# A change to a kernel

A Trainium2 kernel in raw Bass. Each change is traced through the code before it is run; then its result is given, and at the end why.

## The inputs

From the reference program:

~~~python
kernel_name = 'mk_xattn_ffn_d1_seqx_r8_2a81ad'
~~~

The reference program's inputs, by name, type and shape:

~~~text
x: float32 [128, 64, 128]
ctx_1024: float32 [128, 64, 128]
L0_xattn_Wq: float32 [128, 128]
L0_xattn_bq: float32 [128]
L0_xattn_Wk: float32 [128, 128]
L0_xattn_bk: float32 [128]
L0_xattn_Wv: float32 [128, 128]
L0_xattn_bv: float32 [128]
L0_ffn_W_router: float32 [8, 128]
L0_ffn_b_router: float32 [8]
L0_ffn_experts_inter: float32 [8, 128, 512]
L0_ffn_experts_out: float32 [8, 512, 128]
~~~

## The kernel

This version passes the check below. Parts that the changes do not touch are left out, as marked.

~~~python
import concourse.bass as bass
from concourse import mybir
from contextlib import ExitStack
F32 = mybir.dt.float32
F32R = mybir.dt.float32r
BF16 = mybir.dt.bfloat16
I32 = mybir.dt.int32
U32 = mybir.dt.uint32
ALU = mybir.AluOpType
ACT = mybir.ActivationFunctionType
AX = mybir.AxisListType
P = 128
BATCHES, SEQ, D = 128, 64, 128
HEADS, HD = 16, 8
EXPERTS, INNER, TOP_K = 8, 512, 2
TOKENS = BATCHES * SEQ
CAPACITY = -(-TOKENS * 5 // (EXPERTS * 4))
TILES = TOKENS // P
G = 4
CHUNKS = TILES // G
TOK = G * P
SLOTS = EXPERTS * CAPACITY
SLOT_TILES = CAPACITY // P
ROW_GATE, ROW_TOKEN, ROW = D, D + EXPERTS, D + EXPERTS + 8
NO_SLOT = 16384
LN_EPS, L2_EPS = 1e-5, 1e-12
RING = 4
ROWS_RING = 8
PLACES_RING = 4
IT = INNER // P
UNITS = [(0, 1), (1, 1)] + [(c, 2) for c in range(2, CHUNKS, 2)]
LAST = len(UNITS) - 1
DUO = 2 * G
PAIR = 2
GROUPS = SLOT_TILES // PAIR
ALL_GROUPS = EXPERTS * GROUPS
PG = PAIR * P
STEPS = range(-1, CHUNKS + 3)
def valid(chunk):
    return 0 <= chunk < CHUNKS
def after(engine, sem, number):
    if number >= 0:
        engine.wait_ge(sem, number + 1)
def unit_of(chunk):
    return chunk if chunk < 2 else chunk // 2 + 1
def scatters(u):
    return UNITS[u][1] * G * TOP_K
def may_be_full(u):
    return UNITS[u][0] * TOK * TOP_K >= SLOTS
def first_half(s):
    return next((u for u, (first, number) in enumerate(UNITS) if first + number + 1 == s), None)
def second_half(s):
    return first_half(s - 1)
def tiles(u):
    first, number = UNITS[u]
    return slice(first % 2 * G, first % 2 * G + number * G)
class Local:
    def __init__(self, engine, sem):
        self.engine, self.sem, self.count, self.named = engine, sem, 0, {}
    def add(self, instruction, name=None):
        instruction.then_inc(self.sem, 1)
        self.count += 1
        self.named[name] = self.count
    def wait(self, name=None):
        self.engine.wait_ge(self.sem, self.named[name] if name else self.count)
def build(nc, x, ctx_t, wq_t, bq, wkv_t, bkv, wr_t, br, w_in, w_out, out, slots):
    with ExitStack() as stack:
        def sb(name, shape, dt=F32):
            return stack.enter_context(nc.sbuf_tensor(name, shape, dt))
        def sem(name):
            return stack.enter_context(nc.semaphore(name))
# ... lines 72 to 86 left out
        before = sb("before", [P, P], BF16)
        ones = sb("ones", [P, P], BF16)
        iota8 = sb("iota8", [P, EXPERTS])
        slot_no = sb("slot_no", [P, SLOT_TILES])
        token_no = sb("token_no", [P, TILES], I32)
        zeros = sb("zeros", [P, D])
        x_sb = sb("x_sb", [P, RING, G, D])
        ct_sb = sb("ct_sb", [P, RING, TOK])
        rows = sb("rows", [P, ROWS_RING, G, ROW])
        xn = sb("xn", [P, 2, G, D])
        xnt = sb("xnt", [P, TOK])
        qt = sb("qt", [P, 2, TOK])
        kvb = sb("kvb", [P, 2, G, 2, D])
        sq = sb("sq", [P, G, 2, D])
# ... lines 101 to 103 left out
        state = sb("state", [P, 2, G, D])
        x1t = sb("x1t", [P, TOK])
        sums = sb("sums", [P, 2, 2, G, 6])
        mean_var = sb("mean_var", [P, 2, 2, G, 2])
        std = sb("std", [P, 2, G])
        inv = sb("inv", [P, ROWS_RING, 2, G])
        shift = sb("shift", [P, 2, G])
        scaled = sb("scaled", [P, DUO, EXPERTS])
# ... lines 112 to 123 left out
        earlier = sb("earlier", [P, 2, EXPERTS], BF16)
# ... lines 125 to 127 left out
        place_f = sb("place_f", [P, DUO, TOP_K])
        fewest = sb("fewest", [1, LAST + 1], I32)
        place_no = sb("place_no", [P, PLACES_RING, DUO * TOP_K], I32)
        wi_sb = sb("wi_sb", [P, 2, INNER])
        wo_sb = sb("wo_sb", [P, 2, IT * D])
        wi_hi = sb("wi_hi", [P, 2, INNER], F32R)
        wi_lo = sb("wi_lo", [P, 2, INNER], F32R)
        wo_hi = sb("wo_hi", [P, 2, IT * D], F32R)
        wo_lo = sb("wo_lo", [P, 2, IT * D], F32R)
        xg = sb("xg", [P, 2, SLOT_TILES, ROW])
        gate = sb("gate", [P, 2, SLOT_TILES])
        filled = sb("filled", [P, EXPERTS, SLOT_TILES], U32)
        token = sb("token", [P, EXPERTS, SLOT_TILES], I32)
        xgt_hi = sb("xgt_hi", [P, 2, PG], F32R)
        xgt_lo = sb("xgt_lo", [P, 2, PG], F32R)
        hid_hi = sb("hid_hi", [P, 2, IT * PG], F32R)
        hid_lo = sb("hid_lo", [P, 2, IT * PG], F32R)
        yt = sb("yt", [P, 2, PG])
        y_sb = sb("y_sb", [P, 2, SLOT_TILES, D])
        ps0, ps1, ps2, ps3 = [stack.enter_context(nc.psum_tensor(f"ps{i}", [P, 1024], F32)) for i in range(4)]
        ps_kv = ps0[:, :].rearrange("p (g a d) -> p g a d", g=G, a=2)
# ... lines 149 to 155 left out
        def turned(t):
            e, g = t // GROUPS, t % GROUPS
            u = e * (GROUPS + 1) + g + (g >= 2)
            return ps2[:, 512 * (u % 2):512 * (u % 2) + PG]
        def centred(e):
            return ps0[:, 0:INNER] if e == 0 else ps2[:, 0:INNER]
        small_loaded = sem("small_loaded")
        kv_consts_loaded = sem("kv_consts_loaded")
        bias_loaded = sem("bias_loaded")
        consts_made = sem("consts_made")
        x_loaded = [sem(f"x_loaded{b}") for b in range(RING)]
        ct_loaded = [sem(f"ct_loaded{b}") for b in range(RING)]
        rows_sent = [sem(f"rows_sent{u}") for u in range(LAST + 1)]
        x1_stored = [sem(f"x1_stored{b}") for b in range(ROWS_RING)]
        dummies_stored = sem("dummies_stored")
        x_normed, x_turned, xnt_made = map(sem, ("x_normed", "x_turned", "xnt_made"))
        kv_projected, q_projected, qt_made = map(sem, ("kv_projected", "q_projected", "qt_made"))
        kv_copied, kv_squared, kv_rooted, norms_ready, kn_made = map(
            sem, ("kv_copied", "kv_squared", "kv_rooted", "norms_ready", "kn_made"))
        bias_ready, wr_turned, wr_ready = map(sem, ("bias_ready", "wr_turned", "wr_ready"))
        state_summed, state_made, attended, x1_made = map(
            sem, ("state_summed", "state_made", "attended", "x1_made"))
        x1_turned, x1t_made, logits_ready = map(sem, ("x1_turned", "x1t_made", "logits_ready"))
        var_ready, std_ready, scales_ready = map(sem, ("var_ready", "std_ready", "scales_ready"))
        shift_ready, exp_ready, routed_ready, earlier_ready, rank_ready, rank_taken, place_ready = map(
            sem, ("shift_ready", "exp_ready", "routed_ready", "earlier_ready", "rank_ready", "rank_taken", "place_ready"))
        last_summed, last_counted, all_summed, slots_ready = map(
            sem, ("last_summed", "last_counted", "all_summed", "slots_ready"))
        pads_cleared = sem("pads_cleared")
        dve_order = sem("dve_order")
        pool_order = sem("pool_order")
        weights_loaded = [sem(f"weights_loaded{b}") for b in range(2)]
        xg_begun = [sem(f"xg_begun{b}") for b in range(2)]
        xg_loaded = [sem(f"xg_loaded{b}") for b in range(2)]
        wi_centred, weights_high, weights_low = map(sem, ("wi_centred", "weights_high", "weights_low"))
        gates_made = sem("gates_made")
        rows_added = [sem(f"rows_added{b}") for b in range(2)]
        group_turned, xgt_high, xgt_low, up_done, hid_high, hid_low = map(
            sem, ("group_turned", "xgt_high", "xgt_low", "up_done", "hid_high", "hid_low"))
        yt_made, y_turned, down_done, y_made = map(sem, ("yt_made", "y_turned", "down_done", "y_made"))
        x_c = x.rearrange("(c g p) d -> c p g d", g=G, p=P)
        out_c = out[0:TOKENS, :].rearrange("(c g p) d -> c p g d", g=G, p=P)
        slots_e = slots.rearrange("(e j p) r -> e p j r", e=EXPERTS, p=P)
        def norms_of(s):
            return slice(0 if valid(s + 1) else 1, 2 if valid(s - 2) else 1)
        block = stack.enter_context(nc.Block())
        @block.sync
        def _(sp):
            def load(c):
                if not valid(c):
                    return
                if c >= RING:
                    after(sp, x1_made, c - RING)
                    after(sp, kv_projected, c - RING)
                sp.dma_start(ct_sb[:, c % RING, :], ctx_t[:, c * TOK:(c + 1) * TOK]).then_inc(ct_loaded[c % RING], 16)
                sp.dma_start(x_sb[:, c % RING], x_c[c]).then_inc(x_loaded[c % RING], 16)
            def store(c):
                if not valid(c):
                    return
                after(sp, x1_made, c)
                sp.dma_start(out_c[c], rows[:, c % ROWS_RING, :, 0:D]).then_inc(x1_stored[c % ROWS_RING], 16)
            def load_weights(e):
                par = e % 2
                sp.dma_start(wi_sb[:, par, :], w_in[e]).then_inc(weights_loaded[par], 16)
                sp.dma_start(wo_sb[:, par, :].rearrange("p (t h) -> p t h", t=IT),
                             w_out[e].rearrange("(t p) h -> p t h", p=P)).then_inc(weights_loaded[par], 16)
            def load_slots(e):
                par = e % 2
                sp.dma_start(xg[:, par, 0:PAIR, :], slots_e[e][:, 0:PAIR, :]).then_inc(xg_begun[par], 16)
                sp.dma_start(xg[:, par, PAIR:SLOT_TILES, :], slots_e[e][:, PAIR:SLOT_TILES, :]) \
                    .then_inc(xg_loaded[par], 16)
            sp.dma_start(wkv_sb[:, :], wkv_t).then_inc(kv_consts_loaded, 16)
            sp.dma_start(ct_sb[:, 0, :], ctx_t[:, 0:TOK]).then_inc(ct_loaded[0], 16)
            sp.dma_start(bkv_sb[:, :], bkv.rearrange("(a d) -> a d", a=1).broadcast_to([P, 2 * D])) \
                .then_inc(bias_loaded, 16)
            sp.dma_start(br_sb[:, :], br.rearrange("(a d) -> a d", a=1).broadcast_to([P, EXPERTS])) \
                .then_inc(small_loaded, 16)
            for s in STEPS:
                load(s + 2)
                store(s - 1)
                if s == 2:
                    sp.wait_ge(pads_cleared, 1)
                    sp.dma_start(out[TOKENS:TOKENS + P, :], zeros[:, :]).then_inc(dummies_stored, 16)
                    for e in range(2):
                        load_weights(e)
            sp.wait_ge(slots_ready, 1)
            load_slots(0)
            sp.wait_ge(xg_loaded[0], 16)
            load_slots(1)
            for e in range(2, EXPERTS):
                sp.wait_ge(weights_low, 2 * (e - 2) + 2)
                load_weights(e)
                after(sp, group_turned, (e - 2) * GROUPS + GROUPS - 1)
                after(sp, gates_made, e - 2)
                load_slots(e)
        @block.gpsimd
        def _(pool):
            order = Local(pool, pool_order)
            order.add(pool.memset(ident[:, :], 0.0))
            order.add(pool.memset(centre[:, :], -1.0 / D))
            order.add(pool.memset(head_mask[:, :], 1.0))
            order.add(pool.memset(before[:, :], 1.0))
            pool.memset(ones[:, :], 1.0)
            pool.memset(eps_sb[:, :], LN_EPS)
            order.wait()
            order.add(pool.affine_select(out=ident[:, :], in_=ident[:, :], compare_op=ALU.not_equal, fill=1.0,
                                         base=0, pattern=[[-1, P]], channel_multiplier=1))
            pool.affine_select(out=centre[:, :], in_=centre[:, :], compare_op=ALU.not_equal, fill=1.0 - 1.0 / D,
                               base=0, pattern=[[-1, P]], channel_multiplier=1)
            order.add(pool.affine_select(out=head_mask[:, :], in_=head_mask[:, :], compare_op=ALU.is_ge, fill=0.0,
                                         base=0, pattern=[[-HD, HEADS], [0, HD]], channel_multiplier=1))
            order.wait()
            pool.affine_select(out=head_mask[:, :], in_=head_mask[:, :], compare_op=ALU.is_ge, fill=0.0,
                               base=HD - 1, pattern=[[HD, HEADS], [0, HD]], channel_multiplier=-1)
            pool.affine_select(out=before[:, :], in_=before[:, :], compare_op=ALU.is_gt, fill=0.0,
                               base=0, pattern=[[1, P]], channel_multiplier=-1)
            pool.drain().then_inc(consts_made, 2)
            pool.iota(iota8[:, :], pattern=[[1, EXPERTS]], base=0, channel_multiplier=0,
                      allow_small_or_imprecise_dtypes=True)
            pool.iota(slot_no[:, :], pattern=[[P, SLOT_TILES]], base=0, channel_multiplier=1,
                      allow_small_or_imprecise_dtypes=True)
            pool.iota(token_no[:, :], pattern=[[P, TILES]], base=0, channel_multiplier=1)
            pool.iota(token[:, :, :], pattern=[[0, EXPERTS], [0, SLOT_TILES]], base=TOKENS, channel_multiplier=1)
            pool.memset(zeros[:, :], 0.0)
            pool.memset(rows[:, :, :, ROW_TOKEN + 1:ROW], 0.0)
            pool.drain().then_inc(pads_cleared, 1)
            def keep_pace(u, pair):
                c = sum(UNITS[u]) + 1
                if pair == 1 and valid(c):
                    after(pool, x1_made, c)
                if pair == 2 and valid(c + 2):
                    after(pool, q_projected, c + 2)
                if pair == 3 and valid(c + 3):
                    after(pool, kv_projected, c + 3)
                if pair == 4 and valid(c + 1):
                    after(pool, attended, c + 1)
                if pair == 5 and valid(c + 2):
                    after(pool, state_summed, c + 2)
                if pair == 6:
                    if valid(c + 3):
                        after(pool, q_projected, c + 3)
                    elif valid(c + 1):
                        after(pool, x1_made, c + 1)
                if pair == 7:
                    if valid(c + 4):
                        after(pool, kv_projected, c + 4)
                    elif valid(c + 2):
                        after(pool, x1_made, c + 2)
            def scatter(u):
                first, number = UNITS[u]
                for j in range(scatters(u)):
                    c = first + j // (G * TOP_K)
                    if j % 2 == 0:
                        keep_pace(u, j // 2)
                    pool.indirect_dma_start(
                        slots[:, :], bass.IndirectOffsetOnAxis(ap=place_no[:, u % PLACES_RING, j:j + 1], axis=0),
                        rows[:, c % ROWS_RING, j // TOP_K % G, :], None, bounds_check=SLOTS - 1, oob_is_err=False,
                    ).then_inc(rows_sent[u], 16)
            for u in range(LAST + 1):
                if not may_be_full(u):
                    after(pool, place_ready, u)
                    scatter(u)
                elif u < LAST:
                    after(pool, place_ready, u)
                    least = pool.value_load(fewest[0:1, u:u + 1])
                    with pool.If(least < CAPACITY):
                        scatter(u)
                        pool.wait_ge(rows_sent[u], 16 * scatters(u))
                else:
                    for w in range(LAST + 1):
                        if not may_be_full(w):
                            pool.wait_ge(rows_sent[w], 16 * scatters(w))
                    pool.wait_ge(last_counted, 1)
                    least = pool.value_load(fewest[0:1, u:u + 1])
                    with pool.If(least < CAPACITY):
                        after(pool, place_ready, u)
                        scatter(u)
                        pool.wait_ge(rows_sent[u], 16 * scatters(u))
                        pool.sem_inc(slots_ready, 1)
                    with pool.Else():
                        pool.sem_inc(slots_ready, 1)
            for b in range(ROWS_RING):
                pool.wait_ge(x1_stored[b], 16 * (CHUNKS // ROWS_RING))
            pool.wait_ge(dummies_stored, 16)
            for e in range(EXPERTS):
                after(pool, gates_made, e)
                if e > 0:
                    pool.wait_ge(rows_added[(e - 1) % 2], 16 * SLOT_TILES * ((e - 1) // 2 + 1))
                for j in range(SLOT_TILES):
                    if j % PAIR == 0:
                        after(pool, y_made, e * GROUPS + j // PAIR)
                    pool.indirect_dma_start(
                        out[:, :], bass.IndirectOffsetOnAxis(ap=token[:, e, j:j + 1], axis=0),
                        y_sb[:, e % 2, j, :], None, compute_op=ALU.add,
                    ).then_inc(rows_added[e % 2], 16)
            for b in range(2):
                pool.wait_ge(rows_added[b], 16 * SLOT_TILES * (EXPERTS // 2))
        @block.scalar
        def _(act):
            act.dma_start(x_sb[:, 0], x_c[0]).then_inc(x_loaded[0], 16)
            act.dma_start(wq_sb[:, :], wq_t).then_inc(small_loaded, 16)
            act.dma_start(bq_sb[:, :], bq.rearrange("(p a) -> p a", a=1)).then_inc(small_loaded, 16)
            act.dma_start(wr_sb[:, :], wr_t).then_inc(small_loaded, 16)
            act.wait_ge(consts_made, 2)
            act.activation(unused[:, :], eps_sb[:, :], ACT.Sqrt)
            def roots(s):
                if valid(s + 1) or valid(s - 2):
                    after(act, var_ready, s + 1)
                    after(act, scales_ready, s)
                    act.activation(std[:, norms_of(s), :], mean_var[:, s % 2, norms_of(s), :, 1], ACT.Sqrt,
                                   bias=eps_sb[:, :]).then_inc(std_ready, 1)
            def norm1(n):
                after(act, scales_ready, n)
                after(act, x_turned, n - 2)
                for g in range(G):
                    ins = act.activation(xn[:, n % 2, g, :], x_sb[:, n % RING, g, :], ACT.Identity,
                                         scale=inv[:, (n - 1) % ROWS_RING, 0, g:g + 1], bias=shift[:, (n - 1) % 2, g:g + 1])
                ins.then_inc(x_normed, 1)
            def high_part(e, which):
                par = e % 2
                if which == 0:
                    after(act, wi_centred, e)
                    act.copy(wi_hi[:, par, :], centred(e)).then_inc(weights_high, 1)
                else:
                    act.wait_ge(weights_loaded[par], 32 * (e // 2 + 1))
                    act.copy(wo_hi[:, par, :], wo_sb[:, par, :]).then_inc(weights_high, 1)
            for s in STEPS:
                n, l = s + 1, s - 2
                u = first_half(s)
# ... lines 385 to 407 left out
                if valid(n):
                    norm1(n)
                if s == CHUNKS:
                    for which in range(2):
                        high_part(0, which)
                if u is not None:
                    after(act, shift_ready, u)
                    act.activation(expo[:, tiles(u), :], shifted[:, tiles(u), :], ACT.Exp).then_inc(exp_ready, 1)
                    if s + 1 < CHUNKS + 2:
                        act.activation(unused[:, :], eps_sb[:, :], ACT.Sqrt)
            for i in range(-1, ALL_GROUPS + 2):
# ... lines 419 to 431 left out
                if 0 <= y:
                    e = y // GROUPS
                    if y % GROUPS == 0:
                        after(act, gates_made, e)
                        if e >= 2:
                            act.wait_ge(rows_added[e % 2], 16 * SLOT_TILES * (e // 2))
                    after(act, y_turned, y)
                    for q in range(PAIR):
# ... lines 440 to 447 left out
        def _(dve):
            order = Local(dve, dve_order)
            order.add(dve.memset(earlier[:, 0, :], 0.0))
            def spread(scalars, t):
                return scalars.broadcast_to([P, t.stop - t.start, EXPERTS])
            def stats(n):
                dve.wait_ge(x_loaded[n % RING], 16 * (n // RING + 1))
                for g in range(G):
                    ins = dve.bn_stats(sums[:, (n - 1) % 2, 0, g, :], x_sb[:, n % RING, g, :])
                order.add(ins, "sums 1")
            def means(s):
                order.wait("sums 1" if valid(s + 1) else "sums 2")
                for ln in range(2)[norms_of(s)]:
                    for g in range(G):
                        ins = dve.bn_aggr(mean_var[:, s % 2, ln, g, :], sums[:, s % 2, ln, g, :])
                ins.then_inc(var_ready, 1)
            def invert(s):
                after(dve, std_ready, s + 1)
                order.add(dve.reciprocal(inv[:, s % ROWS_RING, norms_of(s), :], std[:, norms_of(s), :]), "inverse")
            def shift_means(s):
                order.wait("inverse")
                if valid(s + 1):
                    dve.scalar_tensor_tensor(shift[:, s % 2, :], mean_var[:, s % 2, 0, :, 0], -1.0,
                                             inv[:, s % ROWS_RING, 0, :], ALU.mult, ALU.mult).then_inc(scales_ready, 1)
                else:
                    dve.sem_inc(scales_ready, 1)
            def sum_squares(s):
                after(dve, kv_squared, s)
                order.add(dve.tensor_reduce(ss[:, :, :, :], sq[:, :, :, :].rearrange("p g a (h i) -> p g a h i", i=HD),
                                            AX.X, ALU.add), "squares")
            def guard_norms(s):
                order.wait("squares")
                dve.tensor_scalar(ss[:, :, :, :], ss[:, :, :, :], L2_EPS * L2_EPS, None, ALU.max).then_inc(norms_ready, 1)
            def mask_state(a):
                after(dve, state_summed, a)
                after(dve, attended, a - 1)
                dve.tensor_tensor(state[:, :, :, :].rearrange("p h g d -> p (h g) d"),
                                  ps_state.rearrange("p h g d -> p (h g) d"),
                                  head_mask[:, None, :].broadcast_to([P, 2 * G, D]),
                                  ALU.mult).then_inc(state_made, 1)
            def norm_products(s):
                after(dve, kv_rooted, s)
                order.add(dve.tensor_tensor(key_scale[:, :, :], kv_norm[:, :, 0, :], kv_norm[:, :, 1, :], ALU.mult), "norms")
            def invert_norms(s):
                order.wait("norms")
                order.add(dve.reciprocal(key_scale[:, :, :], key_scale[:, :, :]), "key scale")
            def scale_keys(s):
                after(dve, kv_copied, s)
                order.wait("key scale")
                keys = kvb[:, s % 2, :, 0, :].rearrange("p g (h i) -> p g h i", i=HD)
                dve.tensor_tensor(keys, keys, key_scale[:, :, :, None].broadcast_to([P, G, HEADS, HD]),
                                  ALU.mult).then_inc(kn_made, 1)
            def residual(a):
                after(dve, attended, a)
                if a >= ROWS_RING:
                    dve.wait_ge(x1_stored[a % ROWS_RING], 16)
                    w = unit_of(a - ROWS_RING)
                    dve.wait_ge(rows_sent[w], 16 * scatters(w))
                dve.tensor_tensor(rows[:, a % ROWS_RING, :, 0:D], x_sb[:, a % RING], ps_o, ALU.add).then_inc(x1_made, 1)
            def stats2(a):
                after(dve, x1_made, a)
                for g in range(G):
                    ins = dve.bn_stats(sums[:, a % 2, 1, g, :], rows[:, a % ROWS_RING, g, 0:D])
                order.add(ins, "sums 2")
            def inverse2(u):
                first, number = UNITS[u]
                k = (first + 2) % ROWS_RING
                return inv[:, k:k + number, 1, :]
            def by_chunk(tile):
                return tile.rearrange("p (k g) e -> p k g e", g=G)
            def experts_of(u):
                t = tiles(u)
# ... lines 520 to 531 left out
            def choices_of(u):
                t = tiles(u)
                number = t.stop - t.start
                order.wait("best numbers")
                order.add(dve.tensor_tensor(
                    chosen[:, t, :, :], best_no[:, t, 0:TOP_K, None].broadcast_to([P, number, TOP_K, EXPERTS]),
                    iota8[:, None, None, :].broadcast_to([P, number, TOP_K, EXPERTS]), ALU.is_equal), "chosen")
                order.add(dve.tensor_scalar(first_slot[:, t, :], best_no[:, t, 0:TOP_K], float(CAPACITY), float(NO_SLOT),
                                            ALU.mult, ALU.add), "first slots")
                order.wait("chosen")
                order.add(dve.tensor_tensor(either[:, t, :], chosen[:, t, 0, :], chosen[:, t, 1, :], ALU.add), "either")
            def step(s):
                n, a, l = s + 1, s - 1, s - 2
                p1, p2 = first_half(s), second_half(s)
                if p2 is not None:
                    first, number = UNITS[p2]
                    t, k, columns = tiles(p2), first % ROWS_RING, number * G * TOP_K
                if valid(n):
                    stats(n)
                if p2 is not None:
                    after(dve, exp_ready, p2)
                    order.wait("either")
# ... lines 554 to 556 left out
                if valid(n) or valid(l):
                    means(s)
                if p2 is not None:
                    after(dve, routed_ready, p2)
                    order.add(dve.tensor_reduce(in_chunk[:, :], routed[:, t, :].rearrange("p g e -> p e g"),
                                                AX.X, ALU.add), "in chunk")
                if valid(s):
                    sum_squares(s)
                if p2 is not None:
                    order.wait("in chunk")
                    dve.tensor_tensor(earlier[:, 1 - p2 % 2, :], earlier[:, p2 % 2, :], in_chunk[:, :],
# ... lines 568 to 570 left out
                elif valid(n) or valid(l):
                    invert(s)
                if s == CHUNKS + 1:
                    dve.wait_ge(last_summed, 1)
                    dve.tensor_reduce(fewest[0:1, LAST:LAST + 1], ps_last[0:1, :], AX.X, ALU.min).then_inc(last_counted, 1)
                if valid(s):
                    guard_norms(s)
                if p2 is not None:
                    after(dve, rank_ready, p2)
                    order.add(dve.scalar_tensor_tensor(fits[:, t, :], ps_rank[:, t, :], float(CAPACITY), routed[:, t, :],
                                                       ALU.is_lt, ALU.mult), "fits")
                    if may_be_full(p2) and p2 < LAST:
                        dve.tensor_reduce(fewest[0:1, p2:p2 + 1], ps_rank[0:1, t.start, :], AX.X, ALU.min)
                    if valid(n) or valid(l):
# ... lines 585 to 588 left out
                if valid(n) or valid(l):
                    shift_means(s)
                if p2 is not None:
                    order.wait("inverse total")
                    order.add(dve.tensor_tensor(coef[:, 0:number, :], total[:, t].rearrange("p (k g) -> p k g", g=G),
# ... lines 594 to 603 left out
                if p2 is not None:
# ... lines 605 to 607 left out
                    order.wait("places by choice")
                    order.add(dve.tensor_reduce(place_f[:, t, :], place_k[:, t, :, :], AX.X, ALU.add), "slots")
                if valid(s):
                    invert_norms(s)
                if p2 is not None:
                    dve.tensor_copy(rows[:, k:k + number, :, ROW_TOKEN].rearrange("p k g -> p (k g)").bitcast(I32),
                                    token_no[:, first * G:(first + number) * G])
                    order.wait("slots")
                    if p2 >= PLACES_RING:
                        dve.wait_ge(rows_sent[p2 - PLACES_RING], 16 * scatters(p2 - PLACES_RING))
                    dve.tensor_tensor(place_no[:, p2 % PLACES_RING, 0:columns],
                                      place_f[:, t, :].rearrange("p g k -> p (g k)"),
                                      first_slot[:, t, :].rearrange("p g k -> p (g k)"), ALU.add).then_inc(place_ready, 1)
                if valid(s):
                    scale_keys(s)
                if p1 is not None:
                    first, number = UNITS[p1]
                    after(dve, logits_ready, first + number - 1)
                    order.add(dve.tensor_tensor(by_chunk(scaled[:, tiles(p1), :]), by_chunk(ps_logit[:, tiles(p1), :]),
                                                inverse2(p1)[:, :, :, None].broadcast_to([P, number, G, EXPERTS]),
                                                ALU.mult), "scaled")
                if valid(a):
                    residual(a)
                if p1 is not None:
                    experts_of(p1)
                if valid(a):
                    stats2(a)
                if p1 is not None:
                    choices_of(p1)
            def split_biases():
# ... lines 638 to 654 left out
            def low_part(e, which):
                par = e % 2
                after(dve, weights_high, 2 * e + which)
                if which == 0:
                    dve.tensor_tensor(wi_lo[:, par, :], centred(e), wi_hi[:, par, :].bitcast(F32),
                                      ALU.subtract).then_inc(weights_low, 1)
                else:
                    dve.tensor_tensor(wo_lo[:, par, :], wo_sb[:, par, :], wo_hi[:, par, :].bitcast(F32),
                                      ALU.subtract).then_inc(weights_low, 1)
            for s in STEPS:
# ... lines 665 to 671 left out
                if s == -1:
                    split_biases()
                if s == CHUNKS:
                    for which in range(2):
                        low_part(0, which)
            dve.wait_ge(all_summed, 1)
            order.add(dve.tensor_tensor(filled[:, :, :], slot_no[:, None, :].broadcast_to([P, EXPERTS, SLOT_TILES]),
                                        ps_count[:, :, None].broadcast_to([P, EXPERTS, SLOT_TILES]), ALU.is_lt), "filled")
            for i in range(-1, ALL_GROUPS):
                t = i + 1
                if t < ALL_GROUPS:
                    e, par = t // GROUPS, t // GROUPS % 2
                    after(dve, xgt_high, t)
                    dve.tensor_tensor(xgt_lo[:, t % 2, :], turned(t),
                                      xgt_hi[:, t % 2, :].bitcast(F32), ALU.subtract).then_inc(xgt_low, 1)
                    if t % GROUPS == 1:
                        dve.wait_ge(xg_loaded[par], 16 * (e // 2 + 1))
                        if e >= 2:
                            after(dve, y_made, (e - 2) * GROUPS + GROUPS - 1)
                        dve.tensor_copy(gate[:, par, :], xg[:, par, :, ROW_GATE + e])
                        if e == 0:
                            order.wait("filled")
                        dve.copy_predicated(token[:, e, :], filled[:, e, :],
                                            xg[:, par, :, ROW_TOKEN].bitcast(I32)).then_inc(gates_made, 1)
                if 0 <= i:
                    after(dve, hid_high, i)
# ... lines 698 to 704 left out
        def _(pe):
            pe.wait_ge(consts_made, 2)
            def centre_wi(e):
                pe.wait_ge(weights_loaded[e % 2], 32 * (e // 2 + 1))
                pe.matmul(centred(e), centre[:, :], wi_sb[:, e % 2, :], start=True, stop=True).then_inc(wi_centred, 1)
            for s in STEPS:
                n, a, l = s + 1, s - 1, s - 2
                u = second_half(s)
                if valid(a):
                    after(pe, kn_made, a)
                    after(pe, state_made, a - 1)
                    for g in range(G):
                        for h in range(2):
                            half = slice(SEQ * h, SEQ * (h + 1))
                            ins = pe.matmul(ps_state[:, h, g, :], kvb[half, a % 2, g, 0, :], kvb[half, a % 2, g, 1, :],
                                            start=True, stop=True)
                    ins.then_inc(state_summed, 1)
                if u is not None:
                    after(pe, routed_ready, u)
                    t = tiles(u)
# ... lines 725 to 731 left out
                if valid(l):
                    after(pe, x1_made, l)
                    after(pe, xnt_made, min(s, CHUNKS - 1))
                    after(pe, x1t_made, l - 1)
                    for g in range(G):
                        ins = pe.transpose(ps_t[:, P * g:P * (g + 1)], rows[:, l % ROWS_RING, g, 0:D], ident[:, :])
                    ins.then_inc(x1_turned, 1)
                if s == 0:
# ... lines 740 to 757 left out
                if valid(l):
                    if l == 0:
                        pe.wait_ge(wr_ready, 1)
                    after(pe, x1t_made, l)
                    if u is not None:
                        after(pe, rank_taken, u)
                    if s == CHUNKS + 1:
                        pe.wait_ge(last_counted, 1)
                    for g in range(G):
# ... lines 767 to 769 left out
                if valid(a):
                    after(pe, qt_made, a)
                    after(pe, state_made, a)
                    after(pe, x1_made, a - 1)
                    for g in range(G):
                        for h in range(2):
                            tokens = slice(P * g + SEQ * h, P * g + SEQ * (h + 1))
                            ins = pe.matmul(ps_o[SEQ * h:SEQ * (h + 1), g, :], qt[:, a % 2, tokens], state[:, h, g, :],
                                            start=True, stop=True)
                    ins.then_inc(attended, 1)
                if s == CHUNKS:
                    after(pe, kv_copied, CHUNKS - 1)
                    centre_wi(0)
                    after(pe, rank_taken, u)
                    after(pe, earlier_ready, u)
                    pe.matmul(ps_last, ones[:, :], earlier[:, 1 - u % 2, :], start=True, stop=True).then_inc(last_summed, 1)
                if valid(n):
# ... lines 787 to 793 left out
                    ins.then_inc(x_turned, 1)
            after(pe, rank_taken, LAST)
            after(pe, earlier_ready, LAST)
            pe.matmul(ps_count, ones[:, :], earlier[:, 1 - LAST % 2, :], start=True, stop=True).then_inc(all_summed, 1)
            for i in range(-1, ALL_GROUPS + 2):
                t, m, y = i + 1, i - 1, i - 2
# ... lines 800 to 811 left out
                if 0 <= i < ALL_GROUPS:
                    e, par = i // GROUPS, i // GROUPS % 2
                    if i % GROUPS == 0:
                        after(pe, weights_low, 2 * e + 1)
                    after(pe, xgt_low, i)
                    after(pe, hid_low, i - 2)
                    for k in range(IT):
                        bank = [ps0, ps1][i % 2][:, PG * k:PG * (k + 1)]
                        w_hi, w_lo = (w[:, par, P * k:P * (k + 1)] for w in (wi_hi, wi_lo))
                        pe.matmul(bank, w_hi, xgt_hi[:, i % 2, :], start=True, stop=False)
                        pe.matmul(bank, w_hi, xgt_lo[:, i % 2, :], start=False, stop=False)
                        ins = pe.matmul(bank, w_lo, xgt_hi[:, i % 2, :], start=False, stop=True)
                    ins.then_inc(up_done, 1)
                    if i % GROUPS == 0 and e + 1 < EXPERTS:
                        centre_wi(e + 1)
                if 0 <= y:
                    after(pe, yt_made, y)
                    after(pe, y_made, y - 2)
                    for q in range(PAIR):
                        ins = pe.transpose(ps3[:, 512 * (y % 2) + PG + P * q:512 * (y % 2) + PG + P * (q + 1)],
                                           yt[:, y % 2, P * q:P * (q + 1)], ident[:, :])
                    ins.then_inc(y_turned, 1)
                if 0 <= m < ALL_GROUPS:
                    par = m // GROUPS % 2
                    after(pe, hid_low, m)
                    after(pe, y_made, m - 2)
                    bank = ps3[:, 512 * (m % 2):512 * (m % 2) + PG]
                    for k in range(IT):
                        h_hi, h_lo = (h[:, m % 2, PG * k:PG * (k + 1)] for h in (hid_hi, hid_lo))
                        w_hi, w_lo = (w[:, par, D * k:D * (k + 1)] for w in (wo_hi, wo_lo))
                        pe.matmul(bank, w_hi, h_hi, start=(k == 0), stop=False)
                        pe.matmul(bank, w_hi, h_lo, start=False, stop=False)
                        ins = pe.matmul(bank, w_lo, h_hi, start=False, stop=(k == IT - 1))
                    ins.then_inc(down_done, 1)
def kernel(x, ctx_1024, L0_xattn_Wq, L0_xattn_bq, L0_xattn_Wk, L0_xattn_bk, L0_xattn_Wv, L0_xattn_bv,
           L0_ffn_W_router, L0_ffn_b_router, L0_ffn_experts_inter, L0_ffn_experts_out):
    import numpy as np
    import concourse.bacc as bacc
    from concourse.bass_utils import run_bass_kernel_spmd
    nc = bacc.Bacc("TRN2", target_bir_lowering=False, num_devices=1)
    arrays = {
        "x": np.asarray(x).reshape(TOKENS, D),
        "ctx_t": np.asarray(ctx_1024).reshape(TOKENS, D).T,
        "wq_t": np.asarray(L0_xattn_Wq).T,
        "bq": np.asarray(L0_xattn_bq),
        "wkv_t": np.concatenate([np.asarray(L0_xattn_Wk).T, np.asarray(L0_xattn_Wv).T], axis=1),
        "bkv": np.concatenate([np.asarray(L0_xattn_bk), np.asarray(L0_xattn_bv)]),
        "wr_t": np.asarray(L0_ffn_W_router).T,
        "br": np.asarray(L0_ffn_b_router),
        "w_in": np.asarray(L0_ffn_experts_inter),
        "w_out": np.asarray(L0_ffn_experts_out),
    }
    arrays = {name: np.ascontiguousarray(a) for name, a in arrays.items()}
    drams = [nc.dram_tensor(name + "_dram", a.shape, F32, kind="ExternalInput").ap() for name, a in arrays.items()]
    out = nc.dram_tensor("out_dram", (TOKENS + P, D), F32, kind="ExternalOutput").ap()
    slots = nc.dram_tensor("slots_dram", (SLOTS, ROW), F32).ap()
    build(nc, *drams, out, slots)
    r = run_bass_kernel_spmd(nc, [{name + "_dram": a for name, a in arrays.items()}], core_ids=[0])
    return r.results[0]["out_dram"][0:TOKENS].reshape(BATCHES, SEQ, D)
~~~

## The check

Each version is built for the chip and then run in the instruction-level simulator with its race detector on. The run must end, and the outputs must be finite and agree with the reference within bounds. A version can fail by a data race, a semaphore race, a deadlock, NaN or inf, wrong values, a read of memory that it has not written, or a refusal by the build. The simulator fills memory that was never written with NaN and refuses most reads of bytes that still belong to an earlier tile.

## Change 1, to the kernel above

~~~diff
--- before.py
+++ after.py
@@ -22,6 +22,7 @@
 SLOTS = EXPERTS * CAPACITY
 SLOT_TILES = CAPACITY // P
 ROW_GATE, ROW_TOKEN, ROW = D, D + EXPERTS, D + EXPERTS + 8
+PARTS = ROW // 16
 NO_SLOT = 16384
 LN_EPS, L2_EPS = 1e-5, 1e-12
 RING = 4
@@ -193,9 +194,10 @@
         group_turned, xgt_high, xgt_low, up_done, hid_high, hid_low = map(
             sem, ("group_turned", "xgt_high", "xgt_low", "up_done", "hid_high", "hid_low"))
         yt_made, y_turned, down_done, y_made = map(sem, ("yt_made", "y_turned", "down_done", "y_made"))
-        x_c = x.rearrange("(c g p) d -> c p g d", g=G, p=P)
-        out_c = out[0:TOKENS, :].rearrange("(c g p) d -> c p g d", g=G, p=P)
-        slots_e = slots.rearrange("(e j p) r -> e p j r", e=EXPERTS, p=P)
+        x_c = x.rearrange("(c p g) d -> c p g d", g=G, p=P)
+        out_c = out[0:TOKENS, :].rearrange("(c p g) r -> c p g r", g=G, p=P)
+        slots_e = slots.rearrange("(e p j) r -> e p j r", e=EXPERTS, p=P)
+        out_parts = out.rearrange("n (q w) -> (n q) w", q=PARTS)
         def norms_of(s):
             return slice(0 if valid(s + 1) else 1, 2 if valid(s - 2) else 1)
         block = stack.enter_context(nc.Block())
@@ -209,16 +211,18 @@
                     after(sp, kv_projected, c - RING)
                 sp.dma_start(ct_sb[:, c % RING, :], ctx_t[:, c * TOK:(c + 1) * TOK]).then_inc(ct_loaded[c % RING], 16)
                 sp.dma_start(x_sb[:, c % RING], x_c[c]).then_inc(x_loaded[c % RING], 16)
-            def store(c):
-                if not valid(c):
+            def store(u):
+                if u is None:
                     return
-                after(sp, x1_made, c)
-                sp.dma_start(out_c[c], rows[:, c % ROWS_RING, :, 0:D]).then_inc(x1_stored[c % ROWS_RING], 16)
+                after(sp, place_ready, u)
+                first, number = UNITS[u]
+                for c in range(first, first + number):
+                    sp.dma_start(out_c[c], rows[:, c % ROWS_RING, :, :]).then_inc(x1_stored[c % ROWS_RING], 16)
             def load_weights(e):
                 par = e % 2
                 sp.dma_start(wi_sb[:, par, :], w_in[e]).then_inc(weights_loaded[par], 16)
                 sp.dma_start(wo_sb[:, par, :].rearrange("p (t h) -> p t h", t=IT),
-                             w_out[e].rearrange("(t p) h -> p t h", p=P)).then_inc(weights_loaded[par], 16)
+                             w_out[e].rearrange("p (t h) -> p t h", t=IT)).then_inc(weights_loaded[par], 16)
             def load_slots(e):
                 par = e % 2
                 sp.dma_start(xg[:, par, 0:PAIR, :], slots_e[e][:, 0:PAIR, :]).then_inc(xg_begun[par], 16)
@@ -232,12 +236,13 @@
                 .then_inc(small_loaded, 16)
             for s in STEPS:
                 load(s + 2)
-                store(s - 1)
+                store(second_half(s - 1))
                 if s == 2:
                     sp.wait_ge(pads_cleared, 1)
-                    sp.dma_start(out[TOKENS:TOKENS + P, :], zeros[:, :]).then_inc(dummies_stored, 16)
+                    sp.dma_start(out[TOKENS:TOKENS + P, 0:D], zeros[:, :]).then_inc(dummies_stored, 16)
                     for e in range(2):
                         load_weights(e)
+            store(LAST)
             sp.wait_ge(slots_ready, 1)
             load_slots(0)
             sp.wait_ge(xg_loaded[0], 16)
@@ -272,10 +277,12 @@
             pool.drain().then_inc(consts_made, 2)
             pool.iota(iota8[:, :], pattern=[[1, EXPERTS]], base=0, channel_multiplier=0,
                       allow_small_or_imprecise_dtypes=True)
-            pool.iota(slot_no[:, :], pattern=[[P, SLOT_TILES]], base=0, channel_multiplier=1,
+            pool.iota(slot_no[:, :], pattern=[[1, SLOT_TILES]], base=0, channel_multiplier=SLOT_TILES,
                       allow_small_or_imprecise_dtypes=True)
-            pool.iota(token_no[:, :], pattern=[[P, TILES]], base=0, channel_multiplier=1)
-            pool.iota(token[:, :, :], pattern=[[0, EXPERTS], [0, SLOT_TILES]], base=TOKENS, channel_multiplier=1)
+            pool.iota(token_no[:, :], pattern=[[TOK * PARTS, CHUNKS], [PARTS, G]], base=0,
+                      channel_multiplier=G * PARTS)
+            pool.iota(token[:, :, :], pattern=[[0, EXPERTS], [0, SLOT_TILES]], base=TOKENS * PARTS,
+                      channel_multiplier=PARTS)
             pool.memset(zeros[:, :], 0.0)
             pool.memset(rows[:, :, :, ROW_TOKEN + 1:ROW], 0.0)
             pool.drain().then_inc(pads_cleared, 1)
@@ -345,7 +352,7 @@
                     if j % PAIR == 0:
                         after(pool, y_made, e * GROUPS + j // PAIR)
                     pool.indirect_dma_start(
-                        out[:, :], bass.IndirectOffsetOnAxis(ap=token[:, e, j:j + 1], axis=0),
+                        out_parts, bass.IndirectOffsetOnAxis(ap=token[:, e, j:j + 1], axis=0),
                         y_sb[:, e % 2, j, :], None, compute_op=ALU.add,
                     ).then_inc(rows_added[e % 2], 16)
             for b in range(2):
@@ -850,7 +857,7 @@
     from concourse.bass_utils import run_bass_kernel_spmd
     nc = bacc.Bacc("TRN2", target_bir_lowering=False, num_devices=1)
     arrays = {
-        "x": np.asarray(x).reshape(TOKENS, D),
+        "x": np.asarray(x).reshape(CHUNKS, G, P, D).transpose(0, 2, 1, 3).reshape(TOKENS, D),
         "ctx_t": np.asarray(ctx_1024).reshape(TOKENS, D).T,
         "wq_t": np.asarray(L0_xattn_Wq).T,
         "bq": np.asarray(L0_xattn_bq),
@@ -859,12 +866,13 @@
         "wr_t": np.asarray(L0_ffn_W_router).T,
         "br": np.asarray(L0_ffn_b_router),
         "w_in": np.asarray(L0_ffn_experts_inter),
-        "w_out": np.asarray(L0_ffn_experts_out),
+        "w_out": np.asarray(L0_ffn_experts_out).reshape(EXPERTS, IT, P, D).transpose(0, 2, 1, 3).reshape(EXPERTS, P, IT * D),
     }
     arrays = {name: np.ascontiguousarray(a) for name, a in arrays.items()}
     drams = [nc.dram_tensor(name + "_dram", a.shape, F32, kind="ExternalInput").ap() for name, a in arrays.items()]
-    out = nc.dram_tensor("out_dram", (TOKENS + P, D), F32, kind="ExternalOutput").ap()
+    out = nc.dram_tensor("out_dram", (TOKENS + P, ROW), F32, kind="ExternalOutput").ap()
     slots = nc.dram_tensor("slots_dram", (SLOTS, ROW), F32).ap()
     build(nc, *drams, out, slots)
     r = run_bass_kernel_spmd(nc, [{name + "_dram": a for name, a in arrays.items()}], core_ids=[0])
-    return r.results[0]["out_dram"][0:TOKENS].reshape(BATCHES, SEQ, D)
+    result = r.results[0]["out_dram"][0:TOKENS, 0:D]
+    return result.reshape(CHUNKS, P, G, D).transpose(0, 2, 1, 3).reshape(BATCHES, SEQ, D)
~~~

### Trace

1. The diff, hunk by hunk.
 - `PARTS = ROW // 16`: ROW is 128+8+8 = 144, so PARTS is 9.
 - `x_c`, `out_c`, `slots_e` become partition-major; `out_parts` views `out` as rows of 16 elements.
 - `store` takes a unit, waits on `place_ready` in place of `x1_made`, and sends all 144 columns of `rows`.
 - `load_weights` reads `w_out[e]` as `p (t h)`.
 - `store(s - 1)` becomes `store(second_half(s - 1))`, with `store(LAST)` after the loop; the dummy store covers columns 0:D.
 - The iotas of `slot_no`, `token_no`, `token` change.
 - The accumulate targets `out_parts`.
 - The host permutes `x` and `w_out`, widens `out` to 144 columns, and undoes the order on return.

2. Token order. The constants are CHUNKS=16, TOK=512, G=4. The host's `transpose(0, 2, 1, 3)` puts original token 512c+128g+p at row 512c+4p+g. `x.rearrange("(c p g) d -> c p g d")` reads that row into `x_sb[p, c % 4, g]`, so SBUF holds the same token at the same place as before. `ctx_t` keeps its original order and still matches. Both first-chunk and later loads use `x_c`. The returned array is reshaped `(CHUNKS, P, G, D)` and transposed back to c, g, p. The two permutations are inverses.

3. Do token numbers agree with that order? `pattern=[[4608, 16], [9, 4]]` with multiplier 36 gives column 4c+g the value 4608c+9g+36p = 9(512c+4p+g). For c=0, p=0, g=1 it is 9; for c=15, p=127, g=3 it is 9·8191 = 73719. In `out_parts`, row 9n starts at element 144n, the start of row n of `out`. The largest number is the dummy 73728+9·127 = 74871, and 128 elements from there end after row 74878 of 74880. Everything is inside. The `tensor_copy` of these integers is exact: the Trainium skill's VectorE page puts exactness below 2^24.

4. Is a two-dimensional iota pattern legal over `token_no[:, :]`, which is [128, 64]? It names 16·4 = 64 elements. `affine_select` on `head_mask[:, :]` likewise gives a two-dimensional pattern to a flat tile; for iota itself the Trainium skill does not say. The count fits exactly.

5. Slots. CAPACITY is 1280 and SLOT_TILES 10. `(e p j)` puts slot 10p+j at partition p, tile j. `slot_no` is j+10p. Scatter writes to e·1280+rank, so `filled` compares the slot number actually loaded. p=0, j=9 gives 9; p=127, j=9 gives 1279. The gate, token and row for a slot all come from the same `xg` row, so they stay together.

6. Could unfilled slots now spoil valid ones? An underfull expert leaves high partitions unfilled in every tile instead of a run of whole tiles. Slots are columns of `xgt_hi` and of the moving operands, so a bad column stays its own column through the products, and a partially filled tile was already possible. `copy_predicated` leaves dummy number 73728+9p there, distinct per partition, so indices within one DMA are unique. Contamination would land in dummy rows, which the host drops, unless the load of slots that were never written is itself refused.

7. Weights. The host forms `w_out[e][p, 128t+h]` from original row 128t+p. The destination is `wo_sb` viewed as [p, t, h]. Both sides are [128, 4, 128] and the values equal the earlier ones.

8. When is each unit stored? UNITS are (0,1), (1,1), (2,2) … (14,2), LAST=8. `second_half` falls at 3, 4, 6, …, 16, 18. So `store` runs at 4, 5, 7, …, 17, and unit 8 would need step 19. STEPS ends at 18; `store(LAST)` supplies it. Every chunk is stored exactly once, so each `x1_stored[b]` reaches 32, which the pool awaits.

9. Are all 144 columns written before the store? Columns 0:128 come from `residual`; column 136 from the `tensor_copy` to `ROW_TOKEN`; 137:144 from the pool's memset. SP passes `sp.wait_ge(pads_cleared, 1)` at s=2, before its first store at s=4. The gate columns 128:136 are written in partly left out lines of `step`. The scatter reads the very same whole rows behind the same `after(pool, place_ready, u)`. The data columns were finished earlier: `stats2` waits on `x1_made` on the same engine. The removed `x1_made` wait is thus covered by `place_ready`.

10. Can DVE overwrite a row still being stored? `residual(a)` for a≥8 waits `x1_stored[a % 8]` at 16, the full count of the first store. Gate and token columns of a chunk are written in its unit's second half: for unit 5, (8,2), at s=12, after `residual(8)` at s=9 and `residual(9)` at s=10. The second store on b waits for `place_ready`, which follows that residual, so the two increments cannot mix.

11. Does later storing close a wait cycle? SP at s=4 does `load(6)`, then waits `place_ready` of unit 0, produced in DVE step 3, needing x only up to chunk 4. Middle trip: at s=11, `load(13)` precedes the store of unit 4, from DVE step 10; `residual(8)` in step 9 needs chunk 0, issued at SP step 4. DVE step 10 also waits `rows_sent[0]`; the pool's pacing for unit 0 reaches `kv_projected` of chunk 6, loaded at SP step 4. At the end, `store(LAST)` needs DVE step 18, which waits nothing SP does later. No cycle appears.

12. Accumulate ordering. The pool waits for all `x1_stored` at 32 and `dummies_stored` before the first add, and for `rows_added` between experts. Adds touch only 128 columns, so unwritten columns 128:144 of dummy rows are never read. Real tokens within an expert are distinct.

13. Is the operand form accepted? `out_parts` has rows of 16 while `y_sb[:, e % 2, j, :]` has 128 per index. The scale per index must be 16 and the moved length 128, from the data side. In the printed form the view is contiguous, (n q) merging with stride 16. The Trainium skill does not say how the builder compares these widths, so this remains the uncertain point; no printed line refuses it.

14. Forecast. Layout, counts and orderings close. The riskiest access is the accumulate into `out_parts`; its addresses are closed by `base=TOKENS * PARTS` with `channel_multiplier=PARTS`, and its order by the `x1_stored` waits. A refusal or a wrong moved length there is the residual risk. The version is expected to pass.

Verdict before the run: it passes the check (chance of passing: 75 in 100).

### Result

The version passed the check. It also gave the right result on a Trainium2 chip.

## Why change 1 passed

A near version failed with a data race:

~~~text
RaceCondition: Single-core race (core 0)
READ(out_dram) without proper synchronization with prior op WRITE(out_dram) that updates None to 16, but this READ only waited on None >= 0. Both are SDMA packets (numbered per (queue, engine) ring, over the whole run, in the order their producers registered them): prior is packet #99 on SWDGE queue 0 (qPoolDynamic) engine 0; current is packet #97 on SWDGE queue 0 (qPoolDynamic) engine 2: different SDMA engines of one queue, and nothing but a waited semaphore orders packets across engines. Remedy: wait the earlier DMA's semaphore before issuing the later one, or keep every packet of one destin [cut]
[cut]
~~~

From that version to this one:

~~~diff
--- before.py
+++ after.py
@@ -23,4 +23,5 @@
 SLOT_TILES = CAPACITY // P
 ROW_GATE, ROW_TOKEN, ROW = D, D + EXPERTS, D + EXPERTS + 8
+PARTS = ROW // 16
 NO_SLOT = 16384
 LN_EPS, L2_EPS = 1e-5, 1e-12
@@ -197,5 +198,5 @@
         out_c = out[0:TOKENS, :].rearrange("(c p g) r -> c p g r", g=G, p=P)
         slots_e = slots.rearrange("(e p j) r -> e p j r", e=EXPERTS, p=P)
-        out_parts = out.rearrange("n (q w) -> (n q) w", w=16)
+        out_parts = out.rearrange("n (q w) -> (n q) w", q=PARTS)
         def norms_of(s):
             return slice(0 if valid(s + 1) else 1, 2 if valid(s - 2) else 1)
@@ -279,6 +280,8 @@
             pool.iota(slot_no[:, :], pattern=[[1, SLOT_TILES]], base=0, channel_multiplier=SLOT_TILES,
                       allow_small_or_imprecise_dtypes=True)
-            pool.iota(token_no[:, :], pattern=[[TOK, CHUNKS], [1, G]], base=0, channel_multiplier=G)
-            pool.iota(token[:, :, :], pattern=[[0, EXPERTS], [0, SLOT_TILES]], base=TOKENS, channel_multiplier=1)
+            pool.iota(token_no[:, :], pattern=[[TOK * PARTS, CHUNKS], [PARTS, G]], base=0,
+                      channel_multiplier=G * PARTS)
+            pool.iota(token[:, :, :], pattern=[[0, EXPERTS], [0, SLOT_TILES]], base=TOKENS * PARTS,
+                      channel_multiplier=PARTS)
             pool.memset(zeros[:, :], 0.0)
             pool.memset(rows[:, :, :, ROW_TOKEN + 1:ROW], 0.0)
~~~

The riskiest place is the accumulate: `out_parts` has rows of 16 elements, while each index moves the 128 columns of `y_sb[:, e % 2, j, :]`, eight such rows. A row of `out` is 144 columns, nine such rows, so the indices must be nine apart. `pattern=[[TOK * PARTS, CHUNKS], [PARTS, G]]` with `channel_multiplier=G * PARTS`, and the dummies' `base=TOKENS * PARTS` with `channel_multiplier=PARTS`, give token n the index 9n. Windows then start 144 elements apart and are 128 wide, so distinct tokens never share bytes.

The near version had the same view, since `w=16` and `q=PARTS` both split 144 columns into 9 by 16, but it numbered tokens n. Windows started 16 elements apart: neighbours shared 112 elements, and any two tokens fewer than eight apart overlapped. Its message reports an SWDGE read of `out_dram` against an earlier write on another SDMA engine. The pair is not named; likely two of these accumulates' packets, of one DMA or of two tiles of one expert, which have no `rows_added` wait between them.

The deciding rule is in the message and on the Trainium skill's DMA page: nothing but a waited semaphore orders packets across engines, and an accumulate beside another access of the same bytes can lose additions. The near version on a chip is not run.

The trace in hindsight. Steps 3 and 12 decided it: index 9n, 128 columns added in a 144-column row, distinct tokens within an expert. Step 3 did not spell out that n alone would make windows overlap.

Step 11 is false in "`kv_projected` of chunk 6, loaded at SP step 4": for unit 0, `keep_pace` has c = 2 and pair 3 waits on c + 3 = 5, loaded at SP step 3. No cycle follows either way.

Step 12 leaves out that, where an expert is underfull, one dummy index can recur at the same partition in several tiles without a wait; those rows are dropped by the host. The version passed with the race detector on, so the run had no such expert.

Step 9 rested on left-out gate lines. Step 13's "must be 16" was a guess; the result settles that the builder accepts the narrow view, and step 4's iota form.

To carry over. When the destination view of an indirect accumulate has rows narrower than the data moved per index, multiply out index times row width and check that windows of different tokens do not overlap, for the dummy numbers as well as the real ones.
